# Reordering the initial weight-block loads on the sync queue and the per-unit activation sequence in the attention set loop

A Trainium2 kernel in raw Bass, reviewed for correctness before it was run.

## The reference

~~~python
import numpy as np
import jax
import jax.numpy as jnp
def _softmax(x, axis=-1):
    return jax.nn.softmax(x, axis=axis)
def _gelu(x):
    return jax.nn.gelu(x, approximate=True)
def _silu(x):
    return jax.nn.silu(x)
def _sigmoid(x):
    return jax.nn.sigmoid(x)
def _layernorm(x, axis=-1, eps=1e-05):
    m = jnp.mean(x, axis=axis, keepdims=True)
    v = jnp.var(x, axis=axis, keepdims=True)
    return (x - m) / jnp.sqrt(v + eps)
def _scatter_add(tgt, idx, src, axis=0):
    return tgt.at[idx].add(src)
def _segment_sum(src, seg, n):
    return jax.ops.segment_sum(src, seg, n)
kernel_name = 'mk_adaln_attn_ffn_d1_seqx_r4_608ff7'
def setup_inputs(seed: int=0):
    np.random.seed(seed)
    _w = jnp.asarray
    def _rec_inputs():
        import jax
        import jax.numpy as jnp
        _rk = jax.random.key(seed)
        x = -7.109e-05 + 0.9999 * jax.random.normal(jax.random.fold_in(_rk, 1), (64, 64, 512), jnp.float32)
        _lenS = 64 - jax.random.randint(jax.random.fold_in(_rk, 7), (64,), 0, max(1, 64 // 4) + 1, jnp.int32)
        _lenS2 = 64 - jax.random.randint(jax.random.fold_in(_rk, 8), (64,), 0, max(1, 64 // 4) + 1, jnp.int32)
        itok_B_0_7 = jax.random.randint(jax.random.fold_in(_rk, 11), (64,), 0, 8, jnp.int32)
        itok_B_0_6 = jax.random.randint(jax.random.fold_in(_rk, 12), (64,), 0, 7, jnp.int32)
        return (x, itok_B_0_7, itok_B_0_6)
    x, itok_B_0_7, itok_B_0_6 = _rec_inputs()
    def _L0_cond_setup():
        import jax, jax.numpy as jnp
        import numpy as np
        B, C, D, T, N_SUBJECTS = (128, 64, 64, 512, 8)
        key = jax.random.key(seed)
        kx, ks, kw = jax.random.split(key, 3)
        x = jax.random.normal(kx, (B, C, T), dtype=jnp.float32)
        subjects = jax.random.randint(ks, (B,), 0, N_SUBJECTS, dtype=jnp.int64)
        weights = jax.random.normal(kw, (N_SUBJECTS, C, D), dtype=jnp.float32) * (1.0 / C ** 0.5)
        return {'x': x, 'subjects': subjects, 'weights': weights}
    _L0_cond_all = _L0_cond_setup()
    _L0_cond_in = {k: v for k, v in _L0_cond_all.items() if k in ('weights',)}
    del _L0_cond_all
    def _L0_attn_setup():
        import jax, jax.numpy as jnp
        import numpy as np
        from jax import lax
        B, L, D = (2, 512, 512)
        H, DK, DV, K = (16, 128, 128, 4)
        Q_DIM = H * DK
        V_DIM = H * DV
        def silu(x):
            return x * jax.nn.sigmoid(x)
        def causal_dwconv(x, w, b):
            Kk = w.shape[1]
            xp = jnp.pad(x, ((0, 0), (Kk - 1, 0), (0, 0)))
            kern = w.T[:, None, :]
            y = lax.conv_general_dilated(xp, kern, window_strides=(1,), padding='VALID', dimension_numbers=('NWC', 'WIO', 'NWC'), feature_group_count=w.shape[0])
            return y + b
        def layernorm(x, w, b, eps=1e-05):
            m = jnp.mean(x, axis=-1, keepdims=True)
            var = jnp.mean((x - m) ** 2, axis=-1, keepdims=True)
            return (x - m) * lax.rsqrt(var + eps) * w + b
        key = jax.random.key(seed)
        ks = jax.random.split(key, 16)
        s = 0.02
        f32 = jnp.float32
        return {'hidden_states': jax.random.normal(ks[0], (B, L, D), f32), 'Wq': jax.random.normal(ks[1], (D, Q_DIM), f32) * s, 'Wk': jax.random.normal(ks[2], (D, Q_DIM), f32) * s, 'Wv': jax.random.normal(ks[3], (D, V_DIM), f32) * s, 'Wb': jax.random.normal(ks[4], (D, H), f32) * s, 'bb': jnp.full((H,), -2.0, f32), 'Wg': jax.random.normal(ks[5], (D, V_DIM), f32) * s, 'Wo': jax.random.normal(ks[6], (V_DIM, D), f32) * s, 'qconv_w': jax.random.normal(ks[7], (Q_DIM, K), f32) * 0.5, 'qconv_b': jnp.zeros((Q_DIM,), f32), 'kconv_w': jax.random.normal(ks[8], (Q_DIM, K), f32) * 0.5, 'kconv_b': jnp.zeros((Q_DIM,), f32), 'qn_w': jnp.ones((DK,), f32), 'qn_b': jnp.zeros((DK,), f32), 'kn_w': jnp.ones((DK,), f32), 'kn_b': jnp.zeros((DK,), f32)}
    _L0_attn_all = _L0_attn_setup()
    _L0_attn_in = {k: v for k, v in _L0_attn_all.items() if k in ('Wq', 'Wk', 'Wv', 'Wb', 'bb', 'Wg', 'Wo', 'qconv_w', 'qconv_b', 'kconv_w', 'kconv_b', 'qn_w', 'qn_b', 'kn_w', 'kn_b')}
    del _L0_attn_all
    def _L0_cond2_setup():
        import jax, jax.numpy as jnp
        import numpy as np
        B, T, D_IN, D_OUT = (16, 512, 512, 512)
        N_ADAPTERS, RANK = (8, 16)
        key = jax.random.key(seed)
        k_x, k_w, k_a, k_b, k_s, k_idx = jax.random.split(key, 6)
        x = jax.random.normal(k_x, (B, T, D_IN), dtype=jnp.float32)
        W = jax.random.normal(k_w, (D_OUT, D_IN), dtype=jnp.float32) * (1.0 / np.sqrt(D_IN))
        A = jax.random.normal(k_a, (N_ADAPTERS, RANK, D_IN), dtype=jnp.float32) * 0.02
        Bm = jax.random.normal(k_b, (N_ADAPTERS, D_OUT, RANK), dtype=jnp.float32) * 0.02
        scalings = jnp.ones((N_ADAPTERS,), dtype=jnp.float32)
        adapter_idx = jax.random.randint(k_idx, (B,), 0, N_ADAPTERS, dtype=jnp.int32)
        return {'x': x, 'W': W, 'A': A, 'Bm': Bm, 'scalings': scalings, 'adapter_idx': adapter_idx}
    _L0_cond2_all = _L0_cond2_setup()
    _L0_cond2_in = {k: v for k, v in _L0_cond2_all.items() if k in ('W', 'A', 'Bm', 'scalings')}
    del _L0_cond2_all
    def _L0_ffn_setup():
        import jax, jax.numpy as jnp
        import numpy as np
        EPS = 1e-08
        QB = 127.0
        key = jax.random.key(seed)
        k1, k2, k3 = jax.random.split(key, 3)
        B, S, DIN, DOUT = (8, 512, 512, 512)
        x = jax.random.normal(k1, (B, S, DIN), dtype=jnp.float32)
        bound = float(np.sqrt(6.0 / DIN))
        weight = jax.random.uniform(k2, (DOUT, DIN), dtype=jnp.float32, minval=-bound, maxval=bound)
        bias = jax.random.normal(k3, (DOUT,), dtype=jnp.float32) * 0.02
        return {'x': x, 'weight': weight, 'bias': bias}
    _L0_ffn_all = _L0_ffn_setup()
    _L0_ffn_in = {k: v for k, v in _L0_ffn_all.items() if k in ('weight', 'bias')}
    del _L0_ffn_all
    return {'x': x, 'itok_B_0_7': itok_B_0_7, 'itok_B_0_6': itok_B_0_6, 'L0_cond_weights': _L0_cond_in['weights'], 'L0_attn_Wq': _L0_attn_in['Wq'], 'L0_attn_Wk': _L0_attn_in['Wk'], 'L0_attn_Wv': _L0_attn_in['Wv'], 'L0_attn_Wb': _L0_attn_in['Wb'], 'L0_attn_bb': _L0_attn_in['bb'], 'L0_attn_Wg': _L0_attn_in['Wg'], 'L0_attn_Wo': _L0_attn_in['Wo'], 'L0_attn_qconv_w': _L0_attn_in['qconv_w'], 'L0_attn_qconv_b': _L0_attn_in['qconv_b'], 'L0_attn_kconv_w': _L0_attn_in['kconv_w'], 'L0_attn_kconv_b': _L0_attn_in['kconv_b'], 'L0_attn_qn_w': _L0_attn_in['qn_w'], 'L0_attn_qn_b': _L0_attn_in['qn_b'], 'L0_attn_kn_w': _L0_attn_in['kn_w'], 'L0_attn_kn_b': _L0_attn_in['kn_b'], 'L0_cond2_W': _L0_cond2_in['W'], 'L0_cond2_A': _L0_cond2_in['A'], 'L0_cond2_Bm': _L0_cond2_in['Bm'], 'L0_cond2_scalings': _L0_cond2_in['scalings'], 'L0_ffn_weight': _L0_ffn_in['weight'], 'L0_ffn_bias': _L0_ffn_in['bias']}
def reference(x, itok_B_0_7, itok_B_0_6, L0_cond_weights, L0_attn_Wq, L0_attn_Wk, L0_attn_Wv, L0_attn_Wb, L0_attn_bb, L0_attn_Wg, L0_attn_Wo, L0_attn_qconv_w, L0_attn_qconv_b, L0_attn_kconv_w, L0_attn_kconv_b, L0_attn_qn_w, L0_attn_qn_b, L0_attn_kn_w, L0_attn_kn_b, L0_cond2_W, L0_cond2_A, L0_cond2_Bm, L0_cond2_scalings, L0_ffn_weight, L0_ffn_bias):
    import jax
    import jax.numpy as jnp
    def _L0_cond_ref(x, subjects, weights):
        import jax, jax.numpy as jnp
        import numpy as np
        B, C, D, T, N_SUBJECTS = (128, 64, 64, 512, 8)
        w = weights[subjects]
        out = jnp.einsum('bct,bcd->bdt', x, w)
        return out
    def _L0_attn_ref(hidden_states, Wq, Wk, Wv, Wb, bb, Wg, Wo, qconv_w, qconv_b, kconv_w, kconv_b, qn_w, qn_b, kn_w, kn_b):
        import jax, jax.numpy as jnp
        import numpy as np
        from jax import lax
        B, L, D = (2, 512, 512)
        H, DK, DV, K = (16, 128, 128, 4)
        Q_DIM = H * DK
        V_DIM = H * DV
        def silu(x):
            return x * jax.nn.sigmoid(x)
        def causal_dwconv(x, w, b):
            Kk = w.shape[1]
            xp = jnp.pad(x, ((0, 0), (Kk - 1, 0), (0, 0)))
            kern = w.T[:, None, :]
            y = lax.conv_general_dilated(xp, kern, window_strides=(1,), padding='VALID', dimension_numbers=('NWC', 'WIO', 'NWC'), feature_group_count=w.shape[0])
            return y + b
        def layernorm(x, w, b, eps=1e-05):
            m = jnp.mean(x, axis=-1, keepdims=True)
            var = jnp.mean((x - m) ** 2, axis=-1, keepdims=True)
            return (x - m) * lax.rsqrt(var + eps) * w + b
        Bs, Ls, Ds = hidden_states.shape
        q = hidden_states @ Wq
        k = hidden_states @ Wk
        v = hidden_states @ Wv
        beta = jax.nn.sigmoid(hidden_states @ Wb + bb)
        gate = silu(hidden_states @ Wg)
        q = silu(causal_dwconv(q, qconv_w, qconv_b))
        k = silu(causal_dwconv(k, kconv_w, kconv_b))
        q = layernorm(q.reshape(Bs, Ls, H, DK), qn_w, qn_b)
        k = layernorm(k.reshape(Bs, Ls, H, DK), kn_w, kn_b)
        v = v.reshape(Bs, Ls, H, DV)
        qs = q.transpose(1, 0, 2, 3)
        ks_ = k.transpose(1, 0, 2, 3)
        vs = v.transpose(1, 0, 2, 3)
        bs = beta.transpose(1, 0, 2)
        S0 = jnp.zeros((Bs, H, DV, DK), hidden_states.dtype)
        def step(S, inp):
            q_t, k_t, v_t, b_t = inp
            b = b_t[..., None, None]
            S = (1.0 - b) * S + b * (v_t[..., :, None] * k_t[..., None, :])
            o_t = jnp.einsum('bhvk,bhk->bhv', S, q_t)
            return (S, o_t)
        _, os = lax.scan(step, S0, (qs, ks_, vs, bs))
        o = os.transpose(1, 0, 2, 3).reshape(Bs, Ls, H * DV)
        o = o * gate
        return o @ Wo
    def _L0_cond2_ref(x, W, A, Bm, scalings, adapter_idx):
        import jax, jax.numpy as jnp
        import numpy as np
        B, T, D_IN, D_OUT = (16, 512, 512, 512)
        N_ADAPTERS, RANK = (8, 16)
        H = jnp.einsum('btd,od->bto', x, W)
        A_b = A[adapter_idx]
        B_b = Bm[adapter_idx]
        s_b = scalings[adapter_idx]
        xa = jnp.einsum('btd,brd->btr', x, A_b)
        delta = jnp.einsum('btr,bor->bto', xa, B_b)
        delta = jax.lax.stop_gradient(delta * s_b[:, None, None])
        return H + delta
    def _L0_ffn_ref(x, weight, bias):
        import jax, jax.numpy as jnp
        import numpy as np
        EPS = 1e-08
        QB = 127.0
        rms = jnp.sqrt(jnp.mean(x * x, axis=-1, keepdims=True) + EPS)
        xn = x / rms
        gamma = jnp.mean(jnp.abs(weight), axis=-1, keepdims=True)
        w_ternary = jnp.clip(jnp.round(weight / (gamma + EPS)), -1.0, 1.0)
        x_scale = jnp.max(jnp.abs(xn), axis=-1, keepdims=True) / QB
        x_q = jnp.clip(jnp.round(xn / (x_scale + EPS)), -QB, QB)
        out = jnp.einsum('bsk,nk->bsn', x_q, w_ternary)
        out = out * gamma[:, 0] * x_scale
        return out + bias
    x = x + _L0_attn_ref(_L0_cond_ref(x, itok_B_0_7, L0_cond_weights), L0_attn_Wq, L0_attn_Wk, L0_attn_Wv, L0_attn_Wb, L0_attn_bb, L0_attn_Wg, L0_attn_Wo, L0_attn_qconv_w, L0_attn_qconv_b, L0_attn_kconv_w, L0_attn_kconv_b, L0_attn_qn_w, L0_attn_qn_b, L0_attn_kn_w, L0_attn_kn_b)
    x = x + _L0_ffn_ref(_L0_cond2_ref(x, L0_cond2_W, L0_cond2_A, L0_cond2_Bm, L0_cond2_scalings, itok_B_0_6), L0_ffn_weight, L0_ffn_bias)
    return x
_drawn_inputs = setup_inputs
def setup_inputs(seed=0):
    import zlib
    import numpy as np
    out = dict(_drawn_inputs(seed))
    spreads = {'L0_attn_bb': (-2.0, 0.2),
     'L0_attn_qconv_b': (0.0, 0.1),
     'L0_attn_kconv_b': (0.0, 0.1),
     'L0_attn_qn_w': (1.0, 0.2),
     'L0_attn_qn_b': (0.0, 0.1),
     'L0_attn_kn_w': (1.0, 0.2),
     'L0_attn_kn_b': (0.0, 0.1),
     'L0_cond2_scalings': (1.0, 0.6)}
    factors = {'L0_ffn_bias': 4.259}
    for name, (base, spread) in spreads.items():
        noise = np.random.default_rng([zlib.crc32(name.encode()), seed]).standard_normal(out[name].shape)
        drawn = base * np.exp(spread * noise) if base else spread * noise
        out[name] = jnp.asarray(drawn.astype(out[name].dtype))
    for name, factor in factors.items():
        out[name] = (out[name] * factor).astype(out[name].dtype)
    return out
~~~

## The kernel before

This version passed the check below.

Parts that the change does not touch are left out, as marked.

~~~python
from contextlib import ExitStack
import concourse.bass as bass
from concourse import mybir
F32 = mybir.dt.float32
F32R = mybir.dt.float32r
BF16 = mybir.dt.bfloat16
I32 = mybir.dt.int32
ALU = mybir.AluOpType
ACT = mybir.ActivationFunctionType
AX = mybir.AxisListType
P = 128
LN_EPS = 1e-5
FFN_EPS = 1e-8
QB = 127.0
ROUND = 1.5 * 2.0**23
SPLIT_ORDER = [("o", 0), ("o", 1), ("o", 2), ("o", 3), ("q", 1), ("k", 1), ("g", 1), ("v", 0),
               ("q", 2), ("k", 2), ("g", 2), ("v", 1), ("q", 3), ("k", 3), ("g", 3), ("v", 2), ("v", 3),
               ("q", 0), ("k", 0), ("g", 0)]
FIRST_BLOCKS = [("v", 0), ("v", 1), ("v", 2), ("v", 3), ("q", 0), ("k", 0), ("g", 0)]
RAW_SLOTS = 2
def adaln_attn_ffn(nc, x, subjects, adapters, cond_w, Wq, Wk, Wv, Wb, bb, Wg, Wo, qconv_w, qconv_b,
                   kconv_w, kconv_b, qn_w, qn_b, kn_w, kn_b, W2, A2, B2, scalings, ffn_w, ffn_b, out):
    B, L, D = x.shape
    H = Wb.shape[1]
    DK = Wq.shape[1] // H
    KC = D // P
    TOK = B * L
    GROUP = 1024
    HALF = 512
    GROUPS = TOK // GROUP
    TILES = GROUP // P
    HT = HALF // P
    ROWS = GROUP // L
    HROWS = HALF // L
    SET = 4
    SETS = H // SET
    UNITS = SET * 2
    BLOCKS = len(SPLIT_ORDER)
    NFIRST = len(FIRST_BLOCKS)
    GBLOCKS = NFIRST + SETS * BLOCKS
    NAD, RANK = A2.shape[0], A2.shape[1]
    PAIRS = TILES // 2
    SMALL = 10
# ... lines 44 to 50 left out
    keep_rows = nc.dram_tensor("keep_rows", [H, TOK], F32).ap()
    w2t_rows = nc.dram_tensor("w2t_rows", [D, D], F32).ap()
    parts = nc.dram_tensor("parts", [SETS + 1, BLOCKS, P, 2, 512], F32).ap()
    tern_rows = nc.dram_tensor("tern_rows", [P, 2, 512], F32).ap()
    lora_parts = nc.dram_tensor("lora_parts", [4, P, D], F32).ap()
    gamma_row = nc.dram_tensor("gamma_row", [D], F32).ap()
    with ExitStack() as ctx:
        def sb(name, shape, dt=F32):
            return ctx.enter_context(nc.sbuf_tensor(name, shape, dt))
        def bank(name):
            return ctx.enter_context(nc.psum_tensor(name, [P, 512], F32))
        def sem(name):
            return ctx.enter_context(nc.semaphore(name))
# ... lines 64 to 69 left out
        w_lo = {n: w_both[n][:, 1] for n in "qkgvo"}
        raw = sb("raw", [P, RAW_SLOTS, D])
        wb_hi, wb_lo = sb("wb_hi", [P, KC, P], F32R), sb("wb_lo", [P, KC, P], F32R)
        ident = sb("ident", [P, P])
# ... lines 74 to 110 left out
        SETUP_LOADS = 1 + KC + 4 + 4 + 1 + 2
        SETUP_DVE = 33
# ... lines 113 to 134 left out
        S = {n: sem(n) for n in names}
        RAISED = {
# ... lines 137 to 150 left out
        def block_no(s, c):
            return s * BLOCKS + NFIRST + c
        def turned_no(g, c):
            return g * KC + (GBLOCKS + c)
        def slot_loads(s, c):
            assert BLOCKS % RAW_SLOTS == 0
            return (s * (BLOCKS // RAW_SLOTS) + (NFIRST + c) // RAW_SLOTS + 1) * 16
        def turned_slot_loads(g, c):
            assert KC % RAW_SLOTS == 0 and GBLOCKS % RAW_SLOTS == NFIRST % RAW_SLOTS
            return (g * (KC // RAW_SLOTS) + (GBLOCKS + c) // RAW_SLOTS + 1) * 16
        def both_parts(name, j):
            if name in "qkg":
# ... lines 163 to 172 left out
        def raw_slot(name, no):
            t = raw[:, no % RAW_SLOTS, :]
            return t.rearrange("p (k c) -> p k c", k=KC) if name in "qkg" else t
        def set_src(name, j, s):
# ... lines 177 to 186 left out
        def _(sp):
# ... lines 188 to 227 left out
                passed(sp)
                for b in range(ROWS):
                    subj = sp.value_load(subj_row[0:1, bass.ds(g * ROWS + b, 1)], min_val=0, max_val=cond_w.shape[0] - 1)
                    at = L * (b % 2)
                    sp.dma_start(cond_pair[at:at + L, b // 2, at:at + L], cond_w[subj]).then_inc(S["cond_in"], 16)
            def group(g, first, last):
                sp.wait_ge(S["summed"], of_group("summed", g, TILES, 0))
                sp.dma_start(acc[:], x_rows[g].rearrange("i p d -> p i d")).then_inc(S["acc_in"], 16)
                if not first:
                    for i in range(4):
                        sp.wait_ge(S[f"out_done{i}"], of_group(f"out_done{i}", g, 4 * TILES, 0))
                else:
                    sp.wait_ge(S["gamma_out"], 16)
                    sp.wait_ge(S["w2t_out"], 16 * KC)
                    sp.wait_ge(S["lora_out"], 80)
                sp.sem_inc(S["out_free"], 1)
                for u in range(2):
                    sp.wait_ge(S["keep_done"], of_group("keep_done", g, 4, 2 * u + 2))
                    sp.dma_start(keep_rows[:, bass.ds(g * GROUP + u * HALF, HALF)], r["qk"[u]][0][0:H, :]
                                 ).then_inc(S["keep_out"], 16)
                with sp.Fori(0, SETS) as s:
                    nxt = (s + 1) % SETS
                    def load_keep(n):
                        sp.wait_ge(S["scanned"], of_set("scanned", g, s, UNITS, max(n - 1, 0)))
                        if n == 0:
                            passed(sp)
                            sp.wait_ge(S["ffn_mm"], of_group("ffn_mm", g, TILES, 0))
                            passed(sp)
                            sp.wait_ge(S["keep_out"], of_group("keep_out", g, 32, 32))
                        passed(sp)
                        row = keep_rows[bass.ds(s * SET + n // 2, 1), bass.ds(g * GROUP + (n % 2) * HALF, HALF)]
                        sp.dma_start(keep[:, n % 2, :], row.broadcast_to([P, HALF])).then_inc(S[f"keep_in{n % 2}"], 16)
                    def load_parts(name, j):
                        if name == "o":
                            sp.wait_ge(S["o_mm"], of_set("o_mm", g, s, TILES, 0))
                            sp.wait_ge(S["h_mm"], of_group("h_mm", g, TILES, 0))
                        elif name == "v":
                            sp.wait_ge(S["v_mm"], of_set("v_mm", g, s, TILES, TILES))
                        else:
                            used = 2 * j if j else UNITS
                            sp.wait_ge(S[f"proj_{name}"], of_set(f"proj_{name}", g, s, UNITS, used))
                        passed(sp)
                        sp.dma_start(both_parts(name, j), parts[nxt if is_ahead(name, j) else s, SPLIT_ORDER.index((name, j))]
                                     ).then_inc(S[f"w{name}_in"], 16)
                    load_keep(0)
                    load_keep(1)
                    if first:
                        for c, (name, j) in enumerate(SPLIT_ORDER):
                            for n in {9: (2,), 11: (3,), 13: (4,), 15: (5,), 17: (6,), 18: (7,)}.get(c, ()):
                                load_keep(n)
                            sp.wait_ge(S["w_split"], block_no(s, c - RAW_SLOTS + 1))
                            passed(sp)
                            done = SPLIT_ORDER[c - RAW_SLOTS]
                            save(*done, s + 1 if is_ahead(*done) and c >= RAW_SLOTS else s)
                            sp.dma_start(raw_slot(name, NFIRST + c), set_src(name, j, nxt if is_ahead(name, j) else s)
                                         ).then_inc(S[f"raw_in{(NFIRST + c) % RAW_SLOTS}"], 16)
                    else:
                        for j in range(SET):
                            load_parts("o", j)
                        for j, keeps in ((1, (2,)), (2, (3, 4)), (3, (5, 6)), (0, (7,))):
                            for name in "qkg":
                                load_parts(name, j)
                            if j == 1:
                                for i in range(SET):
                                    load_parts("v", i)
                            for n in keeps:
                                load_keep(n)
                def load_turned(c):
                    sp.wait_ge(S["w_split"], turned_no(g, c - RAW_SLOTS + 1))
                    sp.dma_start(raw_slot("o", NFIRST + c), w2t_rows[c * P:(c + 1) * P, :]
                                 ).then_inc(S[f"raw_in{(NFIRST + c) % RAW_SLOTS}"], 16)
                for c in range(RAW_SLOTS):
                    load_turned(c)
                for i, t in enumerate((sq_hi["q"], sq_lo["q"], sq_hi["k"], sq_lo["k"])):
                    n = "qk"[i // 2]
                    sp.wait_ge(S[f"var_{n}"], of_set(f"var_{n}", g, SETS, UNITS, 0))
                    sp.dma_start(t[:].bitcast(F32), lora_parts[i]).then_inc(S["lora_in"], 16)
                for n, (t, row) in {"q": (gamma_b, gamma_row), "k": (bias_b, ffn_b)}.items():
                    sp.wait_ge(S[f"n_{n}"], of_set(f"n_{n}", g, SETS, UNITS, 0))
                    sp.dma_start(t[:], row.rearrange("(o d) -> o d", o=1).broadcast_to([P, D])).then_inc(S["rows_in"], 16)
                sp.wait_ge(S["scores"], of_set("scores", g, SETS, UNITS, 0))
                sp.dma_start(r_odd[:], tern_rows).then_inc(S["tern_in"], 16)
                for c in range(RAW_SLOTS, KC):
                    load_turned(c)
                if not last:
                    load_x(g + 1)
                if first:
                    for name in "qkg":
                        sp.wait_ge(S[f"saved_{name}"], 16 * (SETS * 4 + (name == "q")))
                    sp.wait_ge(S["saved_v"], 16 * (SETS + 1) * SET)
                    sp.wait_ge(S["saved_o"], 16 * SETS * SET)
                for i in range(TILES):
                    sp.wait_ge(S["summed"], of_group("summed", g, TILES, i + 1))
                    sp.dma_start(out_rows[g, i], out_tiles[i % 4][:]).then_inc(S[f"out_done{i % 4}"], 16)
            def load_first(c):
                name, j = FIRST_BLOCKS[c]
                if c >= RAW_SLOTS:
                    sp.wait_ge(S["w_split"], c - RAW_SLOTS + 1)
                    save(*FIRST_BLOCKS[c - RAW_SLOTS], 0)
                sp.dma_start(raw_slot(name, c), set_src(name, j, 0)).then_inc(S[f"raw_in{c % RAW_SLOTS}"], 16)
            sp.wait_ge(S["subj_in"], 16)
            load_x(0)
            for c in range(5):
                load_first(c)
            keep_setup()
            for c in range(5, NFIRST):
                load_first(c)
            group(0, True, False)
            with sp.Fori(1, GROUPS - 1) as g:
                group(g, False, False)
            group(GROUPS - 1, False, True)
            for i in range(4):
                sp.wait_ge(S[f"out_done{i}"], 16 * GROUPS * TILES // 4)
        @block.gpsimd
        def _(pool):
            raise_own(pool, "pool")
            pool.memset(ident[:], 0.0).then_inc(S["setup_pool"], 1)
            pool.memset(cond_pair[:], 0.0).then_inc(S["setup_pool"], 1)
            pool.memset(t_["q"][:], 0.0).then_inc(S["setup_pool"], 1)
            pool.memset(eps_ln[:], LN_EPS).then_inc(S["setup_pool"], 1)
            pool.wait_ge(S["setup_pool"], 1)
            pool.affine_select(out=ident[:], in_=ident[:], compare_op=ALU.not_equal, fill=1.0, base=0,
                               pattern=[[-1, P]], channel_multiplier=1).then_inc(S["setup_pool"], 1)
            hot = st[:, 2:4, :].rearrange("p a b -> p (a b)")
            pool.iota(hot, pattern=[[1, NAD]], base=0, channel_multiplier=0,
                      allow_small_or_imprecise_dtypes=True).then_inc(S["setup_pool"], 1)
            pool.wait_ge(S["setup_pool"], 6)
            pool.affine_select(out=hot, in_=hot, compare_op=ALU.is_ge, fill=0.0, base=0,
                               pattern=[[-RANK, NAD]], channel_multiplier=1).then_inc(S["setup_pool"], 1)
            pool.wait_ge(S["setup_pool"], 7)
            pool.affine_select(out=hot, in_=hot, compare_op=ALU.is_ge, fill=0.0, base=RANK - 1,
                               pattern=[[RANK, NAD]], channel_multiplier=-1).then_inc(S["setup_pool"], 1)
            def split(name, j, no_done, slot_no, landed):
                hi, lo = split_parts(name, j)
                src = raw_slot(name, slot_no)
                pool.wait_ge(S[f"raw_in{slot_no % RAW_SLOTS}"], landed)
                passed(pool)
                nc.gpsimd.tensor_scalar(hi, src, 1.0, 0.0, ALU.mult, ALU.add).then_inc(S["w_hi_done"], 1)
                pool.wait_ge(S["w_hi_done"], no_done)
                nc.gpsimd.tensor_tensor(lo, src, hi.bitcast(F32), ALU.subtract).then_inc(S["w_split"], 1)
            for c, (name, j) in enumerate(FIRST_BLOCKS):
                split(name, j, c + 1, c, (c // RAW_SLOTS + 1) * 16)
            def group(g, first):
                with pool.Fori(0, SETS) as s:
                    pool.wait_ge(S["tap_q"], of_set("tap_q", g, s, UNITS * 3, 0))
                    pool.wait_ge(S["tap_k"], of_set("tap_k", g, s, UNITS * 3, 0))
                    pool.wait_ge(S["setup_dve"], SETUP_DVE)
                    nc.gpsimd.tensor_copy(conv[:].rearrange("p a b c -> p a (b c)"),
                                          conv_tab[:].rearrange("p a s b c -> p a s (b c)")[:, :, bass.ds(s, 1), :]
                                          .rearrange("p a s c -> p a (s c)")).then_inc(S["conv_ready"], 1)
                    def split_next(first, last):
                        for c in range(first, last):
                            name, j = SPLIT_ORDER[c]
                            if name == "o":
                                pool.wait_ge(S["o_mm"], of_set("o_mm", g, s, TILES, 0))
                            elif name == "v":
                                pool.wait_ge(S["v_mm"], of_set("v_mm", g, s, TILES, TILES))
                                pool.wait_ge(S["saved_v"], (s + 1) * (16 * SET))
                            else:
                                used = 2 * j if j else UNITS
                                pool.wait_ge(S[f"proj_{name}"], of_set(f"proj_{name}", g, s, UNITS, used))
                                pool.wait_ge(S[f"saved_{name}"], s * 64 + 16 * (j if j else SET))
                            split(name, j, block_no(s, c + 1), NFIRST + c, slot_loads(s, c))
                    def scale_centred(n):
                        for x_ in "qk":
                            pool.wait_ge(S[f"rs_{x_}"], of_set(f"rs_{x_}", g, s, UNITS, n + 1))
                            nc.gpsimd.tensor_tensor(c_[x_][:], c_[x_][:], r[x_][n % 2], ALU.mult).then_inc(S[f"rc_{x_}"], 1)
                    def affine(n):
                        for x_ in "qk":
                            pool.wait_ge(S[f"n_{x_}"], of_set(f"n_{x_}", g, s, UNITS, n + 1))
                            passed(pool)
                            nc.gpsimd.tensor_scalar(r[x_][n % 2], r[x_][n % 2], ln[x_][:, 2:3], ln[x_][:, 1:2],
                                                    ALU.mult, ALU.add).then_inc(S[f"aff_{x_}"], 1)
                    def silu_hi(x_, n):
                        pool.wait_ge(S[f"silu_{x_}"], of_set(f"silu_{x_}", g, s, UNITS, n + 1))
                        passed(pool)
                        nc.gpsimd.tensor_scalar(s_hi[x_][:], y[x_][:], 1.0, 0.0, ALU.mult, ALU.add
                                                ).then_inc(S[f"shi_{x_}"], 1)
                    def gated_lo(n):
                        pool.wait_ge(S["oghi_done"], of_set("oghi_done", g, s, UNITS, n + 1))
                        cols = slice((n % 2) * HALF, (n % 2 + 1) * HALF)
                        nc.gpsimd.tensor_tensor(og_lo[:, n // 2, cols], gt[n % 3][:], og_hi[:, n // 2, cols].bitcast(F32),
                                                ALU.subtract).then_inc(S["oglo_done"], 1)
                    def square_lo(x_, n):
                        pool.wait_ge(S[f"sqhi_{x_}"], of_set(f"sqhi_{x_}", g, s, UNITS, n + 1))
                        pool.wait_ge(S[f"sq_{x_}"], of_set(f"sq_{x_}", g, s, UNITS, n + 1))
                        nc.gpsimd.tensor_tensor(sq_lo[x_][:], y[x_][:], sq_hi[x_][:].bitcast(F32), ALU.subtract
                                                ).then_inc(S[f"sqlo_{x_}"], 1)
                    early = {2: (6, 7), 4: (10, 11), 6: (14, 15)}
                    mid = {0: (0, 2), 1: (4, 5), 2: (7, 8), 3: (8, 9), 4: (11, 12), 5: (12, 13), 6: (15, 16), 7: (16, 17)}
                    late = {0: (2, 4), 1: (5, 6), 3: (9, 10), 5: (13, 14)}
                    for n in range(UNITS):
                        if n > 1:
                            affine(n - 2)
                        if first and n in early:
                            split_next(*early[n])
                        if n:
                            scale_centred(n - 1)
                        silu_hi("q", n)
                        silu_hi("k", n)
                        if first:
                            split_next(*mid[n])
                        square_lo("q", n)
                        square_lo("k", n)
                        if n > 1:
                            gated_lo(n - 2)
                        if first and n in late:
# ... lines 435 to 444 left out
                for c in range(KC):
                    pool.wait_ge(S["o_mm"], of_set("o_mm", g, SETS, TILES, 0))
                    split("o", c, turned_no(g, c + 1), NFIRST + c, turned_slot_loads(g, c))
                for i in range(TILES):
                    if i == 0:
# ... lines 450 to 461 left out
        def _(dve):
# ... lines 463 to 468 left out
            V = nc.vector
# ... lines 470 to 647 left out
                    xs = st[:, 8 + p // 2, pair]
                    small(V.tensor_tensor(st[:, 6, pair], st[:, 1, pair], st[:, 5, pair], ALU.mult))
                    small(V.tensor_scalar(xs, st[:, 6, pair], 1.0 / QB, None, ALU.mult))
                    small(V.tensor_scalar(st[:, 6, pair], xs, FFN_EPS, None, ALU.add))
                    small(V.reciprocal(st[:, 7, pair], st[:, 6, pair]))
                    small(V.tensor_tensor(st[:, 7, pair], st[:, 7, pair], st[:, 5, pair], ALU.mult))
                    assert k[0] == SMALL
                    for i in (2 * p, 2 * p + 1):
                        a = r["qk"[i % 2]][0]
                        V.tensor_scalar(a, h_banks[i % 4][:], st[:, 7, i % HT:i % HT + 1], QB, ALU.mult, ALU.min
                                        ).then_inc(S["qa"], 1)
                        dve.wait_ge(S["qa"], of_group("qa", g, TILES, i + 1))
                        V.tensor_scalar(a, a, -QB, ROUND, ALU.max, ALU.add).then_inc(S["qb"], 1)
                        dve.wait_ge(S["qb"], of_group("qb", g, TILES, i + 1))
                        if i >= 2:
                            dve.wait_ge(S["xq_t"], of_group("xq_t", g, TILES, i - 1))
                        V.tensor_scalar(xq[i % 2], a, ROUND, None, ALU.subtract).then_inc(S["quant"], 1)
                def scale_out(p):
                    for i in (2 * p, 2 * p + 1):
                        dve.wait_ge(S["ffn_mm"], of_group("ffn_mm", g, TILES, i + 1))
                        if i == 0:
                            dve.wait_ge(S["rows_in"], of_group("rows_in", g, 32, 32))
                        if i >= 4:
                            dve.wait_ge(S[f"out_done{i % 4}"], of_group(f"out_done{i % 4}", g, 4 * TILES, 16 * (i // 4)))
                        V.scalar_tensor_tensor(out=out_tiles[i % 4][:], in0=(m0, m1)[i % 2][:],
                                               scalar=st[:, 8 + i // HT, i % HT:i % HT + 1],
                                               in1=gamma_b[:], op0=ALU.mult, op1=ALU.mult).then_inc(S["scaled"], 1)
                x2_low(0)
                adapt(0)
                x2_low(1)
                quantize(0)
                adapt(1)
                quantize(1)
                scale_out(0)
                quantize(2)
                scale_out(1)
                quantize(3)
                scale_out(2)
                scale_out(3)
        @block.scalar
        def _(act):
            raise_own(act, "act")
            A = nc.scalar
            act.wait_ge(S["dense_in"], 32)
            for t in range(KC):
                A.activation(turned_w2[t][:], w2_src[:, KC + t, :], ACT.Abs, accum_out=st[:, 0, t:t + 1]
                             ).then_inc(S["setup_act"], 1)
            with act.Fori(0, GROUPS) as g:
                for i in range(TILES):
                    act.wait_ge(S["ht_mm"], of_group("ht_mm", g, TILES, i + 1))
                    A.activation(ht_hi[:, :, i * P:(i + 1) * P], ht_banks[i % 4][:].rearrange("p (k c) -> p k c", k=KC),
                                 ACT.Identity).then_inc(S["ht_hi_done"], 1)
                for u in range(2):
                    act.wait_ge(S["z_mm"], of_group("z_mm", g, 2, u + 1))
                    A.activation(y["qk"[u]][0:H, :], h_banks[2 + u][0:H, :], ACT.Sigmoid, bias=bb_col[:]
                                 ).then_inc(S["beta_done"], 1)
                with act.Fori(0, SETS) as s:
                    def seed(n):
                        for x_ in "qk":
                            act.wait_ge(S[f"var_{x_}"], of_set(f"var_{x_}", g, s, UNITS, n + 1))
                            if n > 1:
                                act.wait_ge(S["scores"], of_set("scores", g, s, UNITS, n - 1))
                            if n == 0:
                                act.wait_ge(S["keep_out"], of_group("keep_out", g, 32, 32))
                            A.activation(r[x_][n % 2], var[x_][:], ACT.Abs_reciprocal_sqrt, bias=eps_ln[:]
                                         ).then_inc(S[f"rs_{x_}"], 1)
                    def seed_square(n):
                        for x_ in "qk":
                            act.wait_ge(S[f"rs_{x_}"], of_set(f"rs_{x_}", g, s, UNITS, n + 1))
                            A.activation(t_[x_][:], r[x_][n % 2], ACT.Square).then_inc(S[f"r2_{x_}"], 1)
                    def first_tap(x_, n):
                        i, j = "qk".index(x_), n // 2
                        act.wait_ge(S[f"proj_{x_}"], of_set(f"proj_{x_}", g, s, UNITS, n + 1))
                        act.wait_ge(S[f"sqlo_{x_}"], of_set(f"sqlo_{x_}", g, s, UNITS, n))
                        if n == 0:
                            act.wait_ge(S["keep_done"], of_group("keep_done", g, 4, 4))
                        A.activation(y[x_][:], pj[x_][:], ACT.Identity, scale=conv[:, i, j, 3:4],
                                     bias=conv[:, i, j, 4:5]).then_inc(S[f"tap0_{x_}"], 1)
                    def silu(x_, n):
                        act.wait_ge(S[f"tap_{x_}"], of_set(f"tap_{x_}", g, s, UNITS * 3, 3 * n + 3))
                        A.activation(y[x_][:], y[x_][:], ACT.Silu).then_inc(S[f"silu_{x_}"], 1)
                    def squares(x_, n):
                        act.wait_ge(S[f"cen_{x_}"], of_set(f"cen_{x_}", g, s, UNITS, n + 1))
                        if n:
                            act.wait_ge(S[f"var_{x_}"], of_set(f"var_{x_}", g, s, UNITS, n))
                        A.activation(sq_hi[x_][:], cen[x_][:], ACT.Square).then_inc(S[f"sqhi_{x_}"], 1)
                        A.activation(y[x_][:], cen[x_][:], ACT.Square).then_inc(S[f"sq_{x_}"], 1)
                    def keep_centred(x_, n):
                        act.wait_ge(S[f"n_{x_}"], of_set(f"n_{x_}", g, s, UNITS, n))
                        if n == 0:
                            act.wait_ge(S["summed"], of_group("summed", g, TILES, 0))
                        A.activation(c_[x_][:], cen[x_][:], ACT.Identity).then_inc(S[f"cc_{x_}"], 1)
                    def gate(n):
                        act.wait_ge(S["proj_g"], of_set("proj_g", g, s, UNITS, n + 1))
                        if n == 0:
                            act.wait_ge(S["out_free"], of_group("out_free", g, 1, 1))
                        act.wait_ge(S["oglo_done"], of_set("oglo_done", g, s, UNITS, max(n - 2, 0)))
                        A.activation(gt[n % 3][:], pj["g"][:], ACT.Silu).then_inc(S["gated"], 1)
                    act.wait_ge(S["conv_ready"], of_set("conv_ready", g, s, 1, 1))
                    for n in range(UNITS):
                        if n:
                            keep_centred("q", n - 1)
                            keep_centred("k", n - 1)
                        first_tap("q", n)
                        if n:
                            seed(n - 1)
                        first_tap("k", n)
                        silu("q", n)
                        silu("k", n)
                        gate(n)
                        if n:
                            seed_square(n - 1)
                        squares("q", n)
                        squares("k", n)
                    keep_centred("q", UNITS - 1)
                    keep_centred("k", UNITS - 1)
                    seed(UNITS - 1)
                    seed_square(UNITS - 1)
                def x2_high(u):
                    for i in range(HT * u, HT * u + HT):
                        act.wait_ge(S["x2_t"], of_group("x2_t", g, TILES, i + 1))
                        A.activation(og_hi[:, :, i * P:(i + 1) * P], x2_banks[i % 4][:].rearrange("p (k c) -> p k c", k=KC),
                                     ACT.Identity).then_inc(S["x2_hi"], 1)
                def row_stats(p):
                    if p > 1:
                        act.wait_ge(S["small"], of_group("small", g, PAIRS * SMALL, SMALL * (p - 1)))
                    for i in (2 * p, 2 * p + 1):
                        act.wait_ge(S["h_mm"], of_group("h_mm", g, TILES, i + 1))
                        if i:
                            act.wait_ge(S["ssq"], of_group("ssq", g, TILES, i))
                        A.activation(y["k"][:], h_banks[i % 4][:], ACT.Square, accum_out=st[:, 0, i % HT:i % HT + 1]
                                     ).then_inc(S["ssq"], 1)
                    pair = slice(2 * p % HT, 2 * p % HT + 2)
                    act.wait_ge(S["small"], of_group("small", g, PAIRS * SMALL, SMALL * p + 1))
                    A.activation(st[:, 3, pair], st[:, 2, pair], ACT.Abs_reciprocal_sqrt).then_inc(S["seed"], 1)
                def turned(p):
                    for i in (2 * p, 2 * p + 1):
                        act.wait_ge(S["xq_t"], of_group("xq_t", g, TILES, i + 1))
                        if i >= 2:
                            act.wait_ge(S["ffn_mm"], of_group("ffn_mm", g, TILES, i - 1))
                        A.activation(xqt[i % 2], gen[i % 2][:].bitcast(BF16)[:, 0:D], ACT.Identity).then_inc(S["xqt_ev"], 1)
                x2_high(0)
                x2_high(1)
                row_stats(0)
                row_stats(1)
                turned(0)
                row_stats(2)
                turned(1)
                row_stats(3)
                turned(2)
                turned(3)
        @block.tensor
        def _(pe):
            raise_own(pe, "pe")
            T = nc.tensor
            def three(psum, pairs, start=True, stop=True):
                last = None
                for n, (lh, ll, rh, rl) in enumerate(pairs):
                    for m, (a, b) in enumerate(((lh, rh), (lh, rl), (ll, rh))):
                        last = T.matmul(psum, a, b, start=start and n == 0 and m == 0,
                                        stop=stop and n == len(pairs) - 1 and m == 2)
                return last
            pe.wait_ge(S["dense_in"], 32)
            pe.wait_ge(S["setup_in"], 16 * SETUP_LOADS)
            pe.wait_ge(S["setup_dve"], 7)
            for k in range(KC):
                if k >= 2:
                    pe.wait_ge(S["setup_ev"], k - 1)
                if k == 0:
                    pe.wait_ge(S["setup_act"], 4)
                for t in range(KC):
                    mm = T.transpose(gen[k % 2][:, t * P:(t + 1) * P], w2_src[:, t, k * P:(k + 1) * P], ident[:])
                mm.then_inc(S["setup_pe"], 1)
            for k in range(KC):
                mm = T.transpose(m0[:, k * P:(k + 1) * P], a_src[:, k * P:(k + 1) * P], ident[:])
            mm.then_inc(S["setup_pe"], 1)
            for k in range(KC):
                mm = T.transpose(m1[:, k * P:(k + 1) * P], b_src[:, k * P:(k + 1) * P], ident[:])
            mm.then_inc(S["setup_pe"], 1)
            pe.wait_ge(S["setup_dve"], 29)
            for t in range(KC):
                src = xqt[t] if t < 2 else xq[t % 2]
                for k in range(KC):
                    mm = T.transpose(h_banks[t][:].bitcast(BF16)[:, k * P:(k + 1) * P], src[:, k * P:(k + 1) * P],
                                     ident_bf[:])
                mm.then_inc(S["setup_pe"], 1)
            pe.wait_ge(S["setup_ev"], 8)
            pe.wait_ge(S["setup_dve"], SETUP_DVE)
            def group(g, first):
                pe.wait_ge(S["cond_in"], of_group("cond_in", g, 16 * ROWS, 16 * ROWS))
                pe.wait_ge(S["xqt_ev"], of_group("xqt_ev", g, TILES, 0))
                for i in range(TILES):
                    pe.wait_ge(S["x_in"], of_group("x_in", g, 16, 16))
                    if i == 2:
                        pe.wait_ge(S["quant"], of_group("quant", g, TILES, 0))
                    if i >= 4:
                        pe.wait_ge(S["ht_lo_done"], of_group("ht_lo_done", g, TILES, i - 3))
                    for k in range(KC):
                        mm = T.matmul(ht_banks[i % 4][:, k * P:(k + 1) * P], v[:, i, k * P:(k + 1) * P],
                                      cond_pair[:, i, :], start=True, stop=True)
                    mm.then_inc(S["ht_mm"], 1)
                for u in range(2):
                    pe.wait_ge(S["ht_lo_done"], of_group("ht_lo_done", g, TILES, HT * (u + 1)))
                    pe.wait_ge(S["quant"], of_group("quant", g, TILES, 0))
                    cols = slice(u * HALF, (u + 1) * HALF)
                    three(h_banks[2 + u][:], [(wb_hi[:, k, :], wb_lo[:, k, :], ht_hi[:, k, cols], ht_lo[:, k, cols])
                                              for k in range(KC)]).then_inc(S["z_mm"], 1)
                for u in range(2):
# ... lines 856 to 1065 left out
_INS = ['x', 'itok_B_0_7', 'itok_B_0_6', 'L0_cond_weights', 'L0_attn_Wq', 'L0_attn_Wk', 'L0_attn_Wv',
# ... lines 1067 to 1069 left out
_OUTS = [((64, 64, 512), 'float32')]
def kernel(**inputs):
# ... lines 1072 to 1077 left out
    for name in _INS:
        a = _np.ascontiguousarray(inputs[name])
        arrays[f"in_{name}_dram"] = a
        args.append(nc.dram_tensor(f"in_{name}_dram", a.shape, _mybir.dt.from_np(a.dtype), kind="ExternalInput").ap())
    for i, (shape, dtype) in enumerate(_OUTS):
        dt = _mybir.dt.from_np(_np.dtype(dtype))
        args.append(nc.dram_tensor(f"out_{i}_dram", shape, dt, kind="ExternalOutput").ap())
# ... lines 1085 to 1088 left out
~~~

## The change

The change starts the first raw weight blocks before the wait for the subject indices and before the first group of x is fetched. It also finishes all seven first blocks before the setup results are stored, so that the splits on GpSimd begin sooner. On ScalarE, each unit now issues its first convolution taps and the previous unit's reciprocal-square-root seed ahead of copying the previous unit's centred values out of PSUM. VectorE therefore gets its tap work earlier and the copies fill the time in which the taps run.

~~~diff
--- before.py
+++ after.py
@@ -324,15 +324,15 @@
                 if c >= RAW_SLOTS:
                     sp.wait_ge(S["w_split"], c - RAW_SLOTS + 1)
                     save(*FIRST_BLOCKS[c - RAW_SLOTS], 0)
                 sp.dma_start(raw_slot(name, c), set_src(name, j, 0)).then_inc(S[f"raw_in{c % RAW_SLOTS}"], 16)
+            for c in range(RAW_SLOTS):
+                load_first(c)
             sp.wait_ge(S["subj_in"], 16)
             load_x(0)
-            for c in range(5):
+            for c in range(RAW_SLOTS, NFIRST):
                 load_first(c)
             keep_setup()
-            for c in range(5, NFIRST):
-                load_first(c)
             group(0, True, False)
             with sp.Fori(1, GROUPS - 1) as g:
                 group(g, False, False)
             group(GROUPS - 1, False, True)
@@ -744,15 +744,15 @@
                         act.wait_ge(S["oglo_done"], of_set("oglo_done", g, s, UNITS, max(n - 2, 0)))
                         A.activation(gt[n % 3][:], pj["g"][:], ACT.Silu).then_inc(S["gated"], 1)
                     act.wait_ge(S["conv_ready"], of_set("conv_ready", g, s, 1, 1))
                     for n in range(UNITS):
-                        if n:
-                            keep_centred("q", n - 1)
-                            keep_centred("k", n - 1)
                         first_tap("q", n)
                         if n:
                             seed(n - 1)
                         first_tap("k", n)
+                        if n:
+                            keep_centred("q", n - 1)
+                            keep_centred("k", n - 1)
                         silu("q", n)
                         silu("k", n)
                         gate(n)
                         if n:
~~~

## The check

The check is the build for the chip, then a run in the instruction-level simulator with its race detector on. The run must end, and the outputs must be finite and agree with the reference within bounds. The ways it can end:

A. it passes
B. a data race: two accesses to the same memory (SBUF, PSUM or DRAM) that nothing orders, a PSUM bank conflict among them
C. a semaphore race: a wait that different increments can meet, or an increment or clear that is not ordered with a wait and can change what the wait sees
D. deadlock or hang: instructions wait on each other for ever, whether the build finds the cycle, the simulator stops, or the run times out
E. NaN or inf turns up in an output or on the way
F. wrong values: finite, but they differ from the reference by more than the check allows
G. a read of memory that was never written or still holds another tile's data, or an access out of bounds
H. the build refuses the kernel: no space, an operand or instruction that the hardware rules do not allow, or a check of the builder such as low-precision accumulation
I. the chip stops the program with an error

## The review, before the run

**ScalarE order against GpSimd: `c_["q"]`, `c_["k"]`**

This is the place of least trust.

- Writer: `keep_centred(x_, n)` runs `A.activation(c_[x_][:], cen[x_][:], ACT.Identity)` and raises `cc_{x_}`.
- In-place reader and writer: `scale_centred(n)` on GpSimd runs `tensor_tensor(c_[x_][:], c_[x_][:], r[x_][n % 2], ALU.mult)`.
- The only wait in front of it is `pool.wait_ge(S[f"rs_{x_}"], of_set(f"rs_{x_}", g, s, UNITS, n + 1))`. It never waits on `cc_`.

In the old order, trip n of ScalarE ran keep_centred q and k for unit n-1, then first_tap q, then `seed(n - 1)`, which raises `rs_`. ScalarE's queue is in order, so `rs_` at its new count also meant that the copy into `c_` was complete. That one wait covered both operands, `r` and `c_`.

In the new order, trip n runs first_tap q, `seed(n - 1)`, first_tap k, and only then the two `keep_centred(…, n - 1)`. Take n = 1:

- `seed(0)` raises `rs_q` and `rs_k` to 1 in the set's count.
- GpSimd in its own trip 1 calls `scale_centred(0)`, whose wait for 1 is now met.
- ScalarE may still be waiting for `proj_k` in `first_tap("k", 1)`, and has not yet issued the copy into `c_["q"]`.

GpSimd may then read and rewrite `c_` before, during or after ScalarE's write.

Other orderings that might close this:

- `affine(n - 2)` waits for `n_{x_}` at n-1, which concerns the preceding unit, and does not run at n = 1.
- `silu_hi(n)` comes after `scale_centred(n - 1)` in GpSimd's order.
- In the first group, `late[0]` puts splits of two `o` blocks before `scale_centred(0)`. They wait on `o_mm`, `raw_in` and `w_hi_done`, none of which follows from `cc_`. They may delay GpSimd enough to hide the fault in one timing as far as the values go, but they order nothing. Later groups have no splits there.
- In the other direction, `keep_centred(n - 1)` waits for `n_{x_}` at n-1. That covers the previous unit's use of `c_`, not the GpSimd multiply for unit n-1.

So for units 0 to 6 of every set, ScalarE's write and GpSimd's read and write of the same SBUF tile are unordered. Unit 7 is safe, because the tail still runs both `keep_centred` calls before `seed(UNITS - 1)`. If values were compared instead, GpSimd could scale an older tile and the later copy could erase the product.

**`cen` banks.** `keep_centred(n - 1)` still precedes `squares(…, n)`, and the `cc_` increment still follows the read. Eight increments per set are kept. Safe by the visible code.

**`r` and `t_`.** `seed`, `seed_square` and their waits are unchanged in order relative to each other. Safe.

**Deadlock on ScalarE.** The new order would hang if `proj_q`/`proj_k` for unit n, or `var_` for unit n-1, needed `cc_` of unit n-1. The projections feed the taps, and `var_` comes from `squares(n - 1)`, already issued. The omitted PE code leaves a small doubt.

**Sync queue, raw slots.** The slot counts are unchanged: blocks 0 and 1 need no wait, and block c waits for `w_split` at c-1. The last, c = 6, waits for 5 and saves `q` 0. GpSimd's first splits wait only on `raw_in` and its own increments, so loading all seven before `keep_setup()` makes no visible cycle. The `raw_in` targets `(c // RAW_SLOTS + 1) * 16` still match.

**`keep_setup()` later.** Its results are still awaited by `gamma_out`, `w2t_out` and `lora_out` before `out_free`. A setup alias of `raw` or of the `k`/`g` weights in omitted lines could lose an accidental order, but nothing visible indicates one.

**Shapes, dtypes, numerics, build rules.** No instruction's operands change. Only order does.

Chances: A 4%, B 86%, C 1%, D 3%, E 2%, F 3%, G 1%, H 0%, I 0%.

Forecast: B

## The result

The version failed with a data race.

~~~text
RaceCondition: Single-core race (core 0)
WRITE(c_q) without proper synchronization with prior op WRITE(c_q) which is Pool instruction #41, but this WRITE is only synchronized with Pool instructions through #36.
Prior Instruction I-2133 :  PL TensorTensor wait:S[rs_q]>=R[Pool_tmp_2072] out=[dt.float32@c_q_set:[[512, 128], [1, 512]]] in=[dt.float32@c_q_set:[[512, 128], [1, 512]], dt.float32@r_q_set:[[512, 128], [1, 512]]] op=AluOpType.mult  update:S[rc_q]++1
Current Instruction I-4008 : ACT Activation wait:S[summed]>=R[Activation_tmp_4005] out=[dt.float32@c_q_set:[[512, 128], [1, 512]]] in=[dt.float32@cen_q_set:[[512, 128], [1, 512]], 0, 1, 0] func=ActivationFunctionType.Identity  update:S[cc_q]++1
~~~

## The repair

A later version passed the same check. Against the failing version:

~~~diff
--- before.py
+++ after.py
@@ -385,18 +385,19 @@
                                 pool.wait_ge(S["saved_v"], (s + 1) * (16 * SET))
                             else:
                                 used = 2 * j if j else UNITS
                                 pool.wait_ge(S[f"proj_{name}"], of_set(f"proj_{name}", g, s, UNITS, used))
                                 pool.wait_ge(S[f"saved_{name}"], s * 64 + 16 * (j if j else SET))
                             split(name, j, block_no(s, c + 1), NFIRST + c, slot_loads(s, c))
                     def scale_centred(n):
                         for x_ in "qk":
                             pool.wait_ge(S[f"rs_{x_}"], of_set(f"rs_{x_}", g, s, UNITS, n + 1))
+                            pool.wait_ge(S[f"cc_{x_}"], of_set(f"cc_{x_}", g, s, UNITS, n + 1))
                             nc.gpsimd.tensor_tensor(c_[x_][:], c_[x_][:], r[x_][n % 2], ALU.mult).then_inc(S[f"rc_{x_}"], 1)
                     def affine(n):
                         for x_ in "qk":
                             pool.wait_ge(S[f"n_{x_}"], of_set(f"n_{x_}", g, s, UNITS, n + 1))
                             passed(pool)
                             nc.gpsimd.tensor_scalar(r[x_][n % 2], r[x_][n % 2], ln[x_][:, 2:3], ln[x_][:, 1:2],
                                                     ALU.mult, ALU.add).then_inc(S[f"aff_{x_}"], 1)
                     def silu_hi(x_, n):
                         pool.wait_ge(S[f"silu_{x_}"], of_set(f"silu_{x_}", g, s, UNITS, n + 1))
~~~

## Why

**The fault.** ScalarE's `keep_centred` writes `c_[x_]`. GpSimd's `scale_centred` then multiplies the same tile in place. Before the change, `scale_centred` waited only on `rs_{x_}`, which `seed` raises. That was enough because `keep_centred("q", n - 1)` and `keep_centred("k", n - 1)` stood ahead of `seed(n - 1)` in ScalarE's queue. Reaching the `rs_` count implied that the copy was done.

The change moves both copies below `first_tap("k", n)`. Now `seed(n - 1)` raises `rs_` first, and no other wait in `scale_centred` concerns the copy.

**The message, counted out.** The current instruction is the ACT `Identity` from `cen_q_set` to `c_q_set`, and it carries a wait on `S[summed]`. Only the branch `if n == 0:` in `keep_centred` adds that wait, so this is unit 0's copy, issued in trip n = 1. The prior instruction is the Pool multiply on `c_q_set` that waits on `S[rs_q]`.

The two Pool numbers differ by 5. In trip n = 1, ScalarE has passed `first_tap("k", 1)`, which waits for `sqlo_k` at 1. That orders it after Pool's `square_lo("k", 0)`.

After that instruction, with `first` true, `late[0]` is `(2, 4)`. That is two blocks of two Pool instructions each, and the next Pool instruction is `scale_centred(0)` for q. Four splits and one multiply make 5, which fits #36 as `square_lo("k", 0)` and #41 as `scale_centred(0)` in the first set of the first group. The count assumes that waits and `passed(pool)` are not numbered, and that the omitted tail of the loop calls `split_next` for `late` and adds nothing else in between.

The sequence is then as follows:

- `seed(0)` raises `rs_q` to 1.
- GpSimd finishes its splits and multiplies `c_q`.
- ScalarE, after `first_tap("k", 1)`, writes `c_q` with nothing tying it to that multiply.

The message names the multiply as the prior of the two. In that order it scaled whatever the tile held before unit 0's copy, and the copy would have replaced the product with unscaled values.

**The repair.** One line removes the fault: `pool.wait_ge(S[f"cc_{x_}"], of_set(f"cc_{x_}", g, s, UNITS, n + 1))`. `keep_centred` raises `cc_` once per unit, eight times per set. The wait for n + 1 therefore means that unit n's copy has completed.

This orders the producer before the consumer, so it is a cure and does more than silence the check. In the opposite direction, the next unit's copy is still held by `n_{x_}`, whose producer lies in lines left out above. The passing run supports that link.

The `rs_` wait must stay. For units 0 to 6 the copy now follows `seed`. For unit 7 the tail still runs both copies before `seed(UNITS - 1)`, so `cc_` alone would not show that `r` is ready.

**What has nothing to do with it.** The repair leaves ScalarE's new order and the whole sync-queue reordering of `load_first` and `keep_setup` in place, and the check passes. Neither needed to be reverted.

**Not settled.** The run stopped at the first race. Whether units 1 to 6, the `k` tile or later groups would also have been reported is not run, although the same code serves them. What `c_q` held when GpSimd read it is not shown.

## On a chip

It could do harm on a chip, though no chip run is shown. "Trainium Architecture — The Big Picture" in the Trainium skill says that engines run in parallel and that unsynchronised access to the same memory is a real hazard. By the code, GpSimd could scale stale data in `c_` and ScalarE's late copy could then erase the product, giving wrong normalised q and k values.

## The review in hindsight

The review was right in letter and cause. The deciding step was to ask what the single wait in `scale_centred` had been standing for: "In the old order", it wrote, "`rs_` at its new count also meant that the copy into `c_` was complete". It then checked `affine`, `silu_hi`, the splits and the `n_` wait as possible substitutes and found that none of them ordered the copy and the multiply of the same unit.

Its worked case, n = 1 with `seed(0)`, is the trip that the tool's message fits. Its remark that GpSimd "could scale an older tile and the later copy could erase the product" describes the order in which the tool saw the two accesses.

It allowed that the `late[0]` splits "may delay GpSimd enough to hide the fault in one timing". The run shows that they did not, and the review rightly gave them no weight as an ordering. Its view that the sync-queue half was safe is borne out by the repair, which leaves that half alone.

## What to carry to other kernels

When instructions on one engine are reordered, list every semaphore raised by the moved instructions and by those they pass. For each one, ask which earlier writes its waiters were relying on through program order alone. A consumer that reads two operands from the same producer engine may hold a wait for only one of them; unless something else orders the other operand, it relies on that operand's producer being issued first. Give each operand its own wait, as the repair does with `cc_` beside `rs_`.
